# Attention phase: a third score bank in PSUM, with the reciprocal rows and the output projection sharing one bank on a new schedule

A Trainium2 kernel in raw Bass, reviewed for correctness before it was run.

## The reference

~~~python
import numpy as np
import jax
import jax.numpy as jnp
def _softmax(x, axis=-1):
    return jax.nn.softmax(x, axis=axis)
def _gelu(x):
    return jax.nn.gelu(x, approximate=True)
def _silu(x):
    return jax.nn.silu(x)
def _sigmoid(x):
    return jax.nn.sigmoid(x)
def _layernorm(x, axis=-1, eps=1e-05):
    m = jnp.mean(x, axis=axis, keepdims=True)
    v = jnp.var(x, axis=axis, keepdims=True)
    return (x - m) / jnp.sqrt(v + eps)
def _scatter_add(tgt, idx, src, axis=0):
    return tgt.at[idx].add(src)
def _segment_sum(src, seg, n):
    return jax.ops.segment_sum(src, seg, n)
kernel_name = 'mk_recurrent_d1_jaxref_r4_1e742a'
def setup_inputs(seed: int=0):
    np.random.seed(seed)
    _w = jnp.asarray
    def _L0_attn_setup():
        import jax, jax.numpy as jnp
        import numpy as np
        H = 16
        E = 256
        D = E // H
        M = 256
        EPS = 1e-12
        key = jax.random.key(seed)
        ks = jax.random.split(key, 12)
        s = 0.02
        B, S = (8, 256)
        return {'hidden_states': jax.random.normal(ks[0], (B, S, E), jnp.float32), 'Wq': jax.random.normal(ks[1], (E, E), jnp.float32) * s, 'bq': jnp.zeros((E,), jnp.float32), 'Wk': jax.random.normal(ks[2], (E, E), jnp.float32) * s, 'bk': jnp.zeros((E,), jnp.float32), 'Wv': jax.random.normal(ks[3], (E, E), jnp.float32) * s, 'bv': jnp.zeros((E,), jnp.float32), 'dist_emb': jax.random.normal(ks[4], (2 * M - 1, D), jnp.float32) * s, 'Wo': jax.random.normal(ks[5], (E, E), jnp.float32) * s, 'bo': jnp.zeros((E,), jnp.float32), 'ln_gamma': jnp.ones((E,), jnp.float32), 'ln_beta': jnp.zeros((E,), jnp.float32)}
    _L0_attn_in = _L0_attn_setup()
    def _L0_ffn_setup():
        import jax, jax.numpy as jnp
        import numpy as np
        TOP_K = 2
        EPS = 1e-05
        def layer_norm(x, g, b):
            mu = jnp.mean(x, axis=-1, keepdims=True)
            var = jnp.mean(jnp.square(x - mu), axis=-1, keepdims=True)
            return (x - mu) * jax.lax.rsqrt(var + EPS) * g + b
        key = jax.random.key(seed)
        ks = jax.random.split(key, 12)
        B, S, D, F, E = (2, 512, 256, 1024, 8)
        std = 0.02
        return {'x': jax.random.normal(ks[0], (B, S, D), jnp.float32), 'g1': jnp.ones((D,), jnp.float32), 'be1': jnp.zeros((D,), jnp.float32), 'mix_w': jax.random.normal(ks[1], (D, D), jnp.float32) * std, 'mix_b': jnp.zeros((D,), jnp.float32), 'g2': jnp.ones((D,), jnp.float32), 'be2': jnp.zeros((D,), jnp.float32), 'router_w': jax.random.normal(ks[2], (D, E), jnp.float32) * std, 'w1': jax.random.normal(ks[3], (E, D, F), jnp.float32) * std, 'b1': jnp.zeros((E, F), jnp.float32), 'w2': jax.random.normal(ks[4], (E, F, D), jnp.float32) * std, 'b2': jnp.zeros((E, D), jnp.float32)}
    _L0_ffn_in = _L0_ffn_setup()
    _d = {'L0_attn_hidden_states': _L0_attn_in['hidden_states'], 'L0_attn_Wq': _L0_attn_in['Wq'], 'L0_attn_bq': _L0_attn_in['bq'], 'L0_attn_Wk': _L0_attn_in['Wk'], 'L0_attn_bk': _L0_attn_in['bk'], 'L0_attn_Wv': _L0_attn_in['Wv'], 'L0_attn_bv': _L0_attn_in['bv'], 'L0_attn_dist_emb': _L0_attn_in['dist_emb'], 'L0_attn_Wo': _L0_attn_in['Wo'], 'L0_attn_bo': _L0_attn_in['bo'], 'L0_attn_ln_gamma': _L0_attn_in['ln_gamma'], 'L0_attn_ln_beta': _L0_attn_in['ln_beta'], 'L0_ffn_g1': _L0_ffn_in['g1'], 'L0_ffn_be1': _L0_ffn_in['be1'], 'L0_ffn_mix_w': _L0_ffn_in['mix_w'], 'L0_ffn_mix_b': _L0_ffn_in['mix_b'], 'L0_ffn_g2': _L0_ffn_in['g2'], 'L0_ffn_be2': _L0_ffn_in['be2'], 'L0_ffn_router_w': _L0_ffn_in['router_w'], 'L0_ffn_w1': _L0_ffn_in['w1'], 'L0_ffn_b1': _L0_ffn_in['b1'], 'L0_ffn_w2': _L0_ffn_in['w2'], 'L0_ffn_b2': _L0_ffn_in['b2']}
    _x0 = _d['L0_attn_hidden_states']
    _d['L0_attn_hidden_states'] = jax.random.normal(jax.random.fold_in(jax.random.key(seed), 1), (8, 512, 256), dtype=_x0.dtype)
    del _x0
    return _d
def reference(L0_attn_hidden_states, L0_attn_Wq, L0_attn_bq, L0_attn_Wk, L0_attn_bk, L0_attn_Wv, L0_attn_bv, L0_attn_dist_emb, L0_attn_Wo, L0_attn_bo, L0_attn_ln_gamma, L0_attn_ln_beta, L0_ffn_g1, L0_ffn_be1, L0_ffn_mix_w, L0_ffn_mix_b, L0_ffn_g2, L0_ffn_be2, L0_ffn_router_w, L0_ffn_w1, L0_ffn_b1, L0_ffn_w2, L0_ffn_b2):
    def _L0_attn_ref(hidden_states, Wq, bq, Wk, bk, Wv, bv, dist_emb, Wo, bo, ln_gamma, ln_beta):
        import jax, jax.numpy as jnp
        import numpy as np
        H = 16
        E = 256
        D = E // H
        M = 256
        EPS = 1e-12
        B, S, _ = hidden_states.shape
        def heads(x):
            return x.reshape(B, S, H, D).transpose(0, 2, 1, 3)
        q = heads(hidden_states @ Wq + bq)
        k = heads(hidden_states @ Wk + bk)
        v = heads(hidden_states @ Wv + bv)
        scores = jnp.einsum('bhqd,bhkd->bhqk', q, k)
        pos_l = jnp.arange(S)[:, None]
        pos_r = jnp.arange(S)[None, :]
        dist_idx = pos_l - pos_r + M - 1
        pos_emb = dist_emb[dist_idx]
        rel_q = jnp.einsum('bhld,lrd->bhlr', q, pos_emb)
        rel_k = jnp.einsum('bhrd,lrd->bhlr', k, pos_emb)
        scores = (scores + rel_q + rel_k) / jnp.sqrt(jnp.asarray(D, scores.dtype))
        probs = jax.nn.softmax(scores, axis=-1)
        ctx = jnp.einsum('bhqk,bhkd->bhqd', probs, v)
        ctx = ctx.transpose(0, 2, 1, 3).reshape(B, S, E)
        h = ctx @ Wo + bo + hidden_states
        mu = jnp.mean(h, axis=-1, keepdims=True)
        var = jnp.mean(jnp.square(h - mu), axis=-1, keepdims=True)
        out = (h - mu) * jax.lax.rsqrt(var + EPS) * ln_gamma + ln_beta
        return out
    def _L0_ffn_ref(x, g1, be1, mix_w, mix_b, g2, be2, router_w, w1, b1, w2, b2):
        import jax, jax.numpy as jnp
        import numpy as np
        TOP_K = 2
        EPS = 1e-05
        def layer_norm(x, g, b):
            mu = jnp.mean(x, axis=-1, keepdims=True)
            var = jnp.mean(jnp.square(x - mu), axis=-1, keepdims=True)
            return (x - mu) * jax.lax.rsqrt(var + EPS) * g + b
        res = x
        n = layer_norm(x, g1, be1)
        x = res + n + (n @ mix_w + mix_b)
        res = x
        n = layer_norm(x, g2, be2)
        B, S, D = n.shape
        E = w1.shape[0]
        flat = n.reshape(-1, D)
        probs = jax.nn.softmax(flat @ router_w, axis=-1)
        topw, topi = jax.lax.top_k(probs, TOP_K)
        combine = jnp.sum(jax.nn.one_hot(topi, E, dtype=flat.dtype) * topw[..., None], axis=1)
        h = jax.nn.silu(jnp.einsum('td,edf->tef', flat, w1) + b1)
        y = jnp.einsum('tef,efd->ted', h, w2) + b2
        out = jnp.einsum('te,ted->td', combine, y)
        return res + out.reshape(B, S, D)
    x = L0_attn_hidden_states
    xn = _layernorm(x, axis=-1)
    s = _L0_attn_ref(xn, L0_attn_Wq, L0_attn_bq, L0_attn_Wk, L0_attn_bk, L0_attn_Wv, L0_attn_bv, L0_attn_dist_emb, L0_attn_Wo, L0_attn_bo, L0_attn_ln_gamma, L0_attn_ln_beta)
    g = _silu(_L0_ffn_ref(xn, L0_ffn_g1, L0_ffn_be1, L0_ffn_mix_w, L0_ffn_mix_b, L0_ffn_g2, L0_ffn_be2, L0_ffn_router_w, L0_ffn_w1, L0_ffn_b1, L0_ffn_w2, L0_ffn_b2))
    x = x + s * g
    return x
_drawn_inputs = setup_inputs
def setup_inputs(seed=0):
    import zlib
    import numpy as np
    out = dict(_drawn_inputs(seed))
    spreads = {'L0_attn_bq': (0.0, 0.8),
     'L0_attn_bk': (0.0, 0.8),
     'L0_attn_bv': (0.0, 0.565),
     'L0_attn_bo': (0.0, 0.1),
     'L0_attn_ln_gamma': (1.0, 0.2),
     'L0_attn_ln_beta': (0.0, 0.1),
     'L0_ffn_g1': (1.0, 0.2),
     'L0_ffn_be1': (0.0, 0.278),
     'L0_ffn_mix_b': (0.0, 0.328),
     'L0_ffn_g2': (1.0, 0.6),
     'L0_ffn_be2': (0.0, 0.8),
     'L0_ffn_b1': (0.0, 0.8),
     'L0_ffn_b2': (0.0, 0.8)}
    factors = {'L0_attn_Wq': 8.0,
     'L0_attn_Wk': 8.0,
     'L0_attn_Wv': 8.0,
     'L0_attn_dist_emb': 8.0,
     'L0_attn_Wo': 4.132,
     'L0_ffn_router_w': 6.881,
     'L0_ffn_w1': 8.0,
     'L0_ffn_w2': 7.85}
    for name, (base, spread) in spreads.items():
        noise = np.random.default_rng([zlib.crc32(name.encode()), seed]).standard_normal(out[name].shape)
        drawn = base * np.exp(spread * noise) if base else spread * noise
        out[name] = jnp.asarray(drawn.astype(out[name].dtype))
    for name, factor in factors.items():
        out[name] = (out[name] * factor).astype(out[name].dtype)
    return out
~~~

## The kernel before

This version passed the check below.

Parts that the change does not touch are left out, as marked.

~~~python
from contextlib import ExitStack
import concourse.bass as bass
from concourse import mybir
F32 = mybir.dt.float32
BF16 = mybir.dt.bfloat16
I32 = mybir.dt.int32
FR = mybir.dt.float32r
ALU = mybir.AluOpType
ACT = mybir.ActivationFunctionType
AX = mybir.AxisListType
P = 128
B, S, E = 8, 512, 256
H, D = 16, 16
M_POS = 256
NE, F = 8, 1024
TOPK = 2
BH = B * H
ST = S // P
NT = B * ST
KC = E // P
FC = F // P
PARTS = 3
TB = 128
TB_SHIFT = 7
NBLK = TOPK * B * S // TB + NE - 1
SPOTS = 8
FIRST_REL = 10
LAST_REL = 68
REPACKS = (2, 1, 2, 1, 2)
PAIRS = [(0, 2), (1, 1), (2, 0), (0, 1), (1, 0), (0, 0)]
RUNS = [[(0, 0, 48), (48, 0, 32), (80, 0, 16)], [(0, 48, 48), (48, 64, 32), (80, 80, 16)]]
KS = D * len(PAIRS)
SPREAD = [[(0, 4, 0, 32), (1, 4, 0, 32), (2, 8, 32, 16), (6, 8, 0, 16)], [(0, 4, 48, 32), (1, 4, 64, 32), (2, 8, 80, 16), (6, 8, 80, 16)]]
WIN = 2 * S
LT = 4
TILE = S // LT
UN = 8
UNITS = TILE // UN
PIECE = 16
PIECES = TILE // PIECE
KRING = 5
SRING = 6
PITCH = S * S + 1024
EPS_LN, EPS_ATT = 1e-5, 1e-12
SM_SCALE = float(D) ** -0.5
CAP = B * S + TB
ROWS = NE * CAP + (NBLK - TOPK * B * S // TB) * TB
# ... lines 48 to 77 left out
PAIR = 2 * ST
PRING = 3
ZRING = 3
BY_ACT, BY_DVE = (0, 1, 2, 3, 5, 7), (4, 6)
def project(nc, t, keep):
    with ExitStack() as ctx:
        def sb(name, shape, dt=F32):
            return ctx.enter_context(nc.sbuf_tensor(name, shape, dt))
        def sem(name):
            return ctx.enter_context(nc.semaphore(name))
        ident, tabq, tabk = keep["ident"], keep["tabq"], keep["tabk"]
        xn, xnT, wvm, rms2 = keep["xn"], keep["xnT"], keep["wvm"], keep["rms2"]
        turned = [ctx.enter_context(nc.psum_tensor(f"turned{i}", [P, S], F32)) for i in range(2)]
        prod = [ctx.enter_context(nc.psum_tensor(f"qk_product{i}", [P, S], F32)) for i in range(4)]
        once = ctx.enter_context(nc.psum_tensor("once", [P, 2, E], F32))
# ... lines 93 to 118 left out
        def _(sp):
# ... lines 120 to 148 left out
            for b in range(B):
                for k, done in enumerate((s_p0, s_p1, s_p2)):
                    sp.wait_ge(done, 4 * (b + 1) if k == 0 else b + 1)
                    for c in range(4):
                        at = b * H + (c % 2) * (H // KC)
# ... lines 154 to 295 left out
        def _(pe):
# ... lines 297 to 304 left out
            def product(b, c):
                w = (wq, wk)[c // 2]
                if c == 0:
                    pe.wait_ge(s_ta, (b + 1) * KC)
                after(pe, s_r, (b - 1) * 4 + c + 1 if b else 0)
                for k in range(KC):
                    last = nc.tensor.matmul(prod[c][:], w[:, k, (c % 2) * P:(c % 2 + 1) * P], xnT[:, b, k],
                                            start=(k == 0), stop=(k == KC - 1))
                last.then_inc(s_qk, 1)
            turn(0)
            pe.wait_ge(s_wqk, 16 * 3)
            for b in range(B):
# ... lines 317 to 321 left out
                if b == 0:
                    pe.wait_ge(s_w, 16 * 5)
                    pe.wait_ge(s_setup, 2 + KC)
                    for i, w in enumerate((mix, wo)):
                        for k in range(KC):
                            last = nc.tensor.matmul(once[:, i], spread[:, i, k], w[:, k], start=(k == 0), stop=(k == KC - 1))
                    last.then_inc(s_once, 1)
def route(nc, t, keep):
    with ExitStack() as ctx:
        def sb(name, shape, dt=F32):
            return ctx.enter_context(nc.sbuf_tensor(name, shape, dt))
        def sem(name):
            return ctx.enter_context(nc.semaphore(name))
# ... lines 335 to 339 left out
        vm = [ctx.enter_context(nc.psum_tensor(f"v_mix{i}", [P, 2 * E], F32)) for i in range(4)]
        turned = [ctx.enter_context(nc.psum_tensor(f"z_turned{i}", [P, S], F32)) for i in range(2)]
        lg = ctx.enter_context(nc.psum_tensor("logits", [P, PAIR, NE], F32))
        cnt = ctx.enter_context(nc.psum_tensor("counts", [P, 2, NE], F32))
# ... lines 344 to 382 left out
        s_ba, s_bd, s_bs = sem("by_row_by_act"), sem("by_row_by_dve"), keep["stack_stored"]
        block = ctx.enter_context(nc.Block())
        def repack_done(eng, b):
            if b in BY_ACT:
                eng.wait_ge(s_ba, 2 * BY_ACT.index(b) + 2)
            else:
                eng.wait_ge(s_bd, BY_DVE.index(b) + 1)
        def repacked(b, h, n):
# ... lines 391 to 510 left out
        def _(dve):
# ... lines 512 to 570 left out
            def place_pair(p):
# ... lines 572 to 574 left out
                if p == 0:
                    nc.vector.tensor_copy(total[:], here[0][:]).then_inc(s_tot, 1)
                else:
                    nc.vector.tensor_tensor(total[:], total[:], here[p % 2][:], ALU.add).then_inc(s_tot, 1)
                then(nc.vector.tensor_tensor(base[:], cnt[:, 0], first_row[:], ALU.add))
# ... lines 580 to 591 left out
            def finish():
# ... lines 593 to 609 left out
                v.did(nc.vector.memset(fresh_f[:, 0:2], 1.0))
                then(nc.vector.tensor_scalar(owner_f[:], owner_f[:], float(NE - 1), None, ALU.min))
                v.did(nc.vector.tensor_copy(owner[:], owner_f[:]))
                then(nc.vector.tensor_tensor(fresh_f[:, 2:NBLK], owner_f[:, 2:NBLK], owner_f[:, 0:NBLK - 2], ALU.not_equal))
# ... lines 614 to 664 left out
            for b in BY_DVE[1:]:
                repack(b)
        @block.tensor
        def _(pe):
            def v_and_mix(b, i):
# ... lines 670 to 672 left out
                for k in range(KC):
                    last = nc.tensor.matmul(vm[i][:], xnT[:, b, k, i * P:(i + 1) * P], wvm[:, k],
                                            start=(k == 0), stop=(k == KC - 1))
                last.then_inc(s_vm, 1)
            def turn(b):
                pe.wait_ge(s_z, (b + 1) * ST)
                after(pe, s_za, b * KC)
                for k in range(KC):
                    for i in range(ST):
                        last = nc.tensor.transpose(turned[k][:, i * P:(i + 1) * P], z[b // 2 % ZRING][:, b % 2 * ST + i, k * P:(k + 1) * P], ident[:])
                    last.then_inc(s_tz, 1)
            def logits(b):
# ... lines 685 to 687 left out
                for i in range(ST):
                    for k in range(KC):
                        last = nc.tensor.matmul(lg[:, b % 2 * ST + i], zT[:, k, i * P:(i + 1) * P], rw[:, k],
                                                start=(k == 0), stop=(k == KC - 1))
                last.then_inc(s_lg, 1)
# ... lines 693 to 698 left out
            def counts(p):
                pe.wait_ge(s_one, 1)
                pe.wait_ge(s_here, p + 1)
                after(pe, s_slot, p)
                last = nc.tensor.matmul(cnt[:, 0], tri[:], here[p % 2][:], start=True, stop=(p == 0))
                if p:
                    pe.wait_ge(s_tot, p)
                    last = nc.tensor.matmul(cnt[:, 0], ones[:], total[:], start=False, stop=True)
                last.then_inc(s_cnt, 1)
            for b in range(4):
# ... lines 709 to 724 left out
            pe.wait_ge(s_slot, B // 2)
            nc.tensor.matmul(cnt[:, 1], ones[:], total[:], start=True, stop=True).then_inc(s_cnt, 1)
def experts(nc, t, keep, sems):
    with ExitStack() as ctx:
        def sb(name, shape, dt=F32):
            return ctx.enter_context(nc.sbuf_tensor(name, shape, dt))
        def sem(name):
            return sems.enter_context(nc.semaphore(name))
        ident, owner, tabq, tabk = keep["ident"], keep["owner"], keep["tabq"], keep["tabk"]
        row_of, cols, fresh = keep["row_of"], keep["cols"], keep["fresh"]
        up = [ctx.enter_context(nc.psum_tensor(f"up{i}", [P, FC // 2, TB], F32)) for i in range(2)]
        dn = ctx.enter_context(nc.psum_tensor("dn", [P, E], F32))
        tp = ctx.enter_context(nc.psum_tensor("tp", [P, KC, TB], F32))
        rl = [ctx.enter_context(nc.psum_tensor(f"rl{i}", [P, 2, 512], F32)) for i in range(2)]
# ... lines 739 to 766 left out
        TILES = LT * LT
        PER_PIECE = PIECE // UN
        def step(n):
# ... lines 770 to 773 left out
            if tile + 1 < TILES:
                return (1, tile, k // 2, n % 2) if k % 2 == 0 else (0, tile + 1, k // 2, n % 2)
            return 1, tile, k, n % 2
        STEP_OF = {step(n)[:3]: n for n in range(TILES * 2 * UNITS)}
        def square(tile):
            return both[:] if tile % 2 else both[:].rearrange("p s l -> p l s")
        def due(jb, spot):
            x, total, spots = (jb - FIRST_REL) * SPOTS + spot, TILES * 2 * UNITS, (LAST_REL - FIRST_REL) * SPOTS
# ... lines 782 to 796 left out
        def sync(sp):
            def load_k(x):
                after(sp, s_kp, (x - KRING + 1) * PER_PIECE)
                tile, p = x // PIECES, x % PIECES
                for at, row, n in RUNS[1]:
                    src = t["stack"][tile % LT].rearrange("q d l h -> (q d) l h")[row:row + n, p * PIECE:(p + 1) * PIECE]
                    sp.dma_start(kst[x % KRING][at:at + n], src).then_inc(s_kl[x % KRING], 16)
            def load_q(lt, p):
# ... lines 805 to 823 left out
            for tile in range(TILES):
                for u in range(UNITS):
                    n = tile * UNITS + u
                    sp.wait_ge(s_qa, n + 1)
                    at = (tile % LT * LT + tile // LT) * TILE * TILE + u * UN * TILE
                    sp.dma_start(t["rel"][:, at:at + UN * TILE], out[n % SRING][:].rearrange("p u s -> p (u s)")).then_inc(s_os[n % SRING], 16)
                    x = ((tile + 1) * UNITS + u) // PER_PIECE - 1 + KRING
                    if u % PER_PIECE == 0 and x < TILES * PIECES:
                        load_k(x)
                    if tile % LT == LT - 1 and tile + 1 < TILES and u % PER_PIECE == PER_PIECE - 1:
                        load_q(tile // LT + 1, u // PER_PIECE)
            rel_stored(sp)
        def gpsimd(pool):
# ... lines 837 to 874 left out
        def scalar(act):
            def relative(jb, spot):
                for side, tile, u, r in due(jb, spot):
                    if side == 0:
                        act.wait_ge(s_kp, tile * UNITS + u + 1)
                        if tile == 0 and u == 0:
                            act.wait_ge(s_bs, 16 * 2)
                        if tile:
                            act.wait_ge(s_qa, (tile - 1) * UNITS + u + 1)
                        if tile % 2:
                            dst, src = both[:, :, u * UN:(u + 1) * UN], rl[r][:].rearrange("p a (b l) -> p l (a b)", l=TILE)
                        else:
                            dst, src = both[:, u * UN:(u + 1) * UN], rl[r][:].rearrange("p a (b l) -> p (a b) l", l=TILE)
                        nc.scalar.copy(dst, src).then_inc(s_kc, 1)
# ... lines 889 to 900 left out
        def vector(dve):
# ... lines 902 to 919 left out
            for jb in range(NBLK):
# ... lines 921 to 932 left out
                nc.vector.tensor_tensor(yo[slot][:], dn[:], b2[slot], ALU.add).then_inc(s_y, 1)
        def tensor(pe):
            def relative(jb, spot):
                for side, tile, u, r in due(jb, spot):
                    lt, rt, n = tile // LT, tile % LT, tile * UNITS + u
                    x = tile * PIECES + u // PER_PIECE
                    if side == 0:
                        if u % PER_PIECE == 0:
                            pe.wait_ge(s_kl[x % KRING], (x // KRING + 1) * 16 * len(RUNS[0]))
                    else:
                        if u % PER_PIECE == 0 and rt == 0:
                            pe.wait_ge(s_ql[u // PER_PIECE], (lt + 1) * 16 * len(RUNS[0]))
                    if STEP_OF[side, tile, u] >= 2:
                        was, its_tile, its_u, _ = step(STEP_OF[side, tile, u] - 2)
                        pe.wait_ge((s_kc, s_qa)[was], its_tile * UNITS + its_u + 1)
                    for i in range(UN):
                        at = u * UN + i
                        dst = rl[r][:, i // 4, i % 4 * TILE:(i % 4 + 1) * TILE]
                        if side == 0:
                            lhs = kst[x % KRING][:, at % PIECE]
                            rhs = tabk[:, bass.ds((S - 1) - (rt * TILE + at) + lt * TILE, TILE)]
                        else:
                            lhs = qst[:, at // PIECE, at % PIECE]
                            rhs = tabq[:, bass.ds((S - 1) - (lt * TILE + at) + rt * TILE, TILE)]
                        last = nc.tensor.matmul(dst, lhs, rhs, start=True, stop=True)
                    last.then_inc((s_kp, s_qp)[side], 1)
            def turn_rows(jb):
# ... lines 960 to 962 left out
                for k in range(KC):
                    last = nc.tensor.transpose(tp[:, k], xr[slot][:, k * P:(k + 1) * P], ident[:])
                last.then_inc(s_tp, 1)
            turn_rows(0)
            for jb in range(NBLK):
# ... lines 968 to 970 left out
                for f in range(FC):
                    if f % (FC // 2) == 0:
                        after(pe, s_h, (jb - 1) * FC + f + FC // 2)
                    for c in range(KC):
                        mm = nc.tensor.matmul(up[f // (FC // 2)][:, f % (FC // 2)], w1[slot][:, c, f * P:(f + 1) * P], xT[slot][:, c],
                                              start=(c == 0), stop=(c == KC - 1))
                    if f % (FC // 2) == FC // 2 - 1:
# ... lines 978 to 984 left out
                for f in range(FC):
                    pe.wait_ge(s_h, jb * FC + f + 1)
                    mm = nc.tensor.matmul(dn[:], hid[:, f], w2[slot][:, f], start=(f == 0), stop=(f == FC - 1))
                    if f == FC - 1:
                        mm.then_inc(s_dn, 1)
                    if f % 2:
                        relative(jb, SPOTS // 2 + f // 2)
        return dict(sync=sync, gpsimd=gpsimd, scalar=scalar, vector=vector, tensor=tensor, rel_stored=rel_stored, y_stored=y_stored,
                    products_read=products_read, gaps_cleared=gaps_cleared)
def attention(nc, t, keep, sems, before):
    with ExitStack() as ctx:
        def sb(name, shape, dt=F32):
            return ctx.enter_context(nc.sbuf_tensor(name, shape, dt))
        def sem(name):
            return sems.enter_context(nc.semaphore(name))
        ident, slots, pair_w = keep["ident"], keep["slots"], keep["pair_w"]
        HG = 4
        NG = H // HG
        GROUPS = B * NG
        HEADS = B * H
        AHEAD = 2
        NO = 2
        OCTETS = B * NO
        PROJECTS, LAST_PROJECTS = (4, 5, 6, 7, 9, 10, 11, 12), (4, 5, 5, 6, 7, 7, 8, 8)
        sc = [ctx.enter_context(nc.psum_tensor(f"sc{i}", [P, S], F32)) for i in range(2)]
        pt = [ctx.enter_context(nc.psum_tensor(f"pt{i}", [P, S], F32)) for i in range(2)]
        cx = [ctx.enter_context(nc.psum_tensor(f"cx{i}", [P, S], F32)) for i in range(2)]
        rows_ps = ctx.enter_context(nc.psum_tensor("recip_rows_ps", [P, S], F32))
        wo_ps = ctx.enter_context(nc.psum_tensor("wo_ps", [P, 2, E], F32))
        wo = sb("wo_sb", [P, NO, E])
        gb = sb("gamma_beta", [P, 2, E])
        bo, one_row = keep["bo"], keep["tabq"][0:1, 0:2 * P].bitcast(F32)
        room = keep["square"][:].rearrange("p a b -> p (a b)").rearrange("p (n x) -> p n x", n=2 * HG)
        rq = [room[:, i].rearrange("p (c x) -> p c x", c=LT) for i in range(HG)]
        sm = [room[:, HG + i].rearrange("p (t s) -> p t s", t=ST) for i in range(HG)]
        rows = [keep["late_by_head"][i][:].rearrange("k h l -> k (h l)").rearrange("k (n g s) -> k n g s", n=2, g=HG) for i in range(2)]
        qs, ks = [r[:, 0] for r in rows], [r[:, 1] for r in rows]
        vc = sb("values", [P, ST, 2 * HG * D])
        vs = [sb(f"vs{i}", [P, ST, 2 * HG * 2 * D]) for i in range(2)]
        least = sb("row_least", [P, HG, ST])
        pT = [sb(f"probsT{i}", [P, HG, ST, S]) for i in range(2)]
        es = sb("exp_sum", [P, 2, ST, 2 * HG])
        er = sb("exp_recip", [P, ST * 2 * HG])
        ex = sb("recip_spread", [P, 2, ST, P])
        rc = sb("recip_rows", [P, S])
        cT = [sb(f"ctxT{i}", [P, NO, S]) for i in range(2)]
        xo = sb("xo", [P, ST, E])
        xx = sb("xx", [P, ST, E])
        hh = sb("hh", [P, ST, E])
        oo = sb("oo", [P, ST, E])
        ax = [sb(f"x1_back{i}", [P, ST, E]) for i in range(2)]
# ... lines 1036 to 1042 left out
        s_gap, s_vp = sem("value_gaps_cleared"), sem("values_spread")
        s_sc, s_su, s_e = sem("scores_done"), sem("scores_taken"), sem("exp_done")
        s_pt, s_pa, s_pd = sem("probs_turned"), sem("probsT_by_act"), sem("probsT_by_dve")
        s_cx, s_inv, s_er = sem("group_ctx_done"), sem("sums_inverted"), sem("recips_spread")
        s_bc, s_rc, s_ct = sem("recip_rows_done"), sem("recip_rows_taken"), sem("ctxT_ready")
        s_wo, s_hh, s_st = sem("wo_done"), sem("out_summed"), sem("out_stat_steps")
        s_seed, s_norm, s_pl = sem("root_seeded"), sem("out_normed"), sem("pool_steps")
        s_pre, s_fin, s_end = sem("last_prepared"), sem("last_finished"), sem("last_stored")
# ... lines 1051 to 1055 left out
        def sync(sp):
            def load_qk(g):
                i = g % 2
                after(sp, s_sc, (g - 1) * HG * ST)
                for dst, side in ((qs, 0), (ks, 1)):
                    for at, apart, row, n in SPREAD[side]:
                        src = t["parts"].rearrange("q d h s -> (q d) h s")[row:row + n, g * HG:(g + 1) * HG]
# ... lines 1063 to 1065 left out
            for g in range(GROUPS):
# ... lines 1067 to 1069 left out
                for j in range(HG):
                    n = g * HG + j
                    after(sp, s_su, (n - HG + 1) * ST)
                    src = t["rel"][n, 0:S * S].rearrange("(c p x) -> p c x", c=LT, p=P)
                    for c in range(0, LT, 2):
                        sp.dma_start(rq[j][:, c:c + 2], src[:, c:c + 2]).then_inc(s_rq[j], 16)
                    if n == HG - 1:
# ... lines 1077 to 1079 left out
                        sp.dma_start(gb[:], t["ln"].partition_broadcast(P)).then_inc(s_const, 16)
                    if (j == 2 and g % 2 == 0 and g) or n == HG - 1:
                        o, cols = g // 2, 2 * HG * D
                        after(sp, s_vp, 2 * o)
                        src = t["va"][b * S:(b + 1) * S].rearrange("(t p) e -> p t e", p=P)
                        sp.dma_start(vc[:], src[:, :, o % NO * cols:(o % NO + 1) * cols]).then_inc(s_vl, 16)
            for half in range(2):
                sp.wait_ge(s_fin, 2 * half + 2)
                dst = t["out"][(B - 1) * S:B * S].rearrange("(p t) e -> p t e", t=ST)
                sp.dma_start(dst[:, 2 * half:2 * half + 2], hh[:, 2 * half:2 * half + 2]).then_inc(s_end, 16)
            sp.wait_ge(s_end, 32)
        def gpsimd(pool):
            for i in range(2):
                nc.gpsimd.memset(vs[i][:], 0.0).then_inc(s_gap, 1)
            def spread(o):
                pool.wait_ge(s_vl, (o + 1) * 16)
                if o < 2:
                    pool.wait_ge(s_gap, o + 1)
                else:
                    pool.wait_ge(s_cx, 2 * (o - 1))
                for q in range(2):
# ... lines 1101 to 1126 left out
            def finish(b):
# ... lines 1128 to 1139 left out
                for i in range(ST):
                    nc.gpsimd.tensor_scalar(oo[:, i], hh[:, i], mv[:, i, 0:1], work[:, 2, i:i + 1],
                                            ALU.subtract, ALU.mult).then_inc(s_norm, 1)
                pool.wait_ge(s_norm, (b + 1) * ST)
# ... lines 1144 to 1162 left out
            def reload(b):
                after(pool, s_hh, 2 * b)
                pool.dma_start(xo[:], t["xn"][b * S:(b + 1) * S].rearrange("(p t) e -> p t e", t=ST)).then_inc(s_xo, 16)
                pool.dma_start(xx[:], t["x"][b * S:(b + 1) * S].rearrange("(p t) e -> p t e", t=ST)).then_inc(s_xx, 16)
            for b in range(B):
# ... lines 1168 to 1184 left out
        def scalar(act):
            def exponent(n, i):
                g, j = n // HG, n % HG
                if j == 0 and i == 0 and g % 2 == 0:
                    after(act, s_er, g // 2 - 1)
                act.wait_ge(s_su, n * ST + i + 1)
                nc.scalar.activation(sm[j][:, i], sm[j][:, i], ACT.Exp, bias=least[:, j, i:i + 1], scale=-1.0,
                                     accum_out=es[:, g // 2 % 2, i, 2 * j + g % 2:2 * j + g % 2 + 1]).then_inc(s_e, 1)
            def take(n, r):
                if n % HG == 0 and r == 0:
                    after(act, s_cx, n // HG - 1)
                act.wait_ge(s_pt, n * ST + r + 1)
# ... lines 1197 to 1200 left out
            for n in range(AHEAD):
                for i in range(ST):
                    exponent(n, i)
            for n in range(HEADS):
                for i in range(ST):
                    if i % 2 == 0:
                        take(n, i)
                    if n + AHEAD < HEADS:
                        exponent(n + AHEAD, i)
                if n % H == 13:
                    gate(n // H)
        def vector(dve):
            nc.vector.memset(one_row[:], 1.0).then_inc(s_zero, 1)
            def score(n, i):
                j = n % HG
                if i == 0:
                    dve.wait_ge(s_rq[j], (n // HG + 1) * 16 * 2)
                    after(dve, s_pt, (n - HG + 1) * ST)
                dve.wait_ge(s_sc, n * ST + i + 1)
                nc.vector.memset(spare[:, i:i + 1], 0.0)
                nc.vector.tensor_tensor_reduce(sm[j][:, i].rearrange("p (c s) -> p c s", c=LT), sc[i % 2][:].rearrange("p (c s) -> p c s", c=LT),
                                               rq[j][:, :, i * TILE:(i + 1) * TILE], -SM_SCALE, 3.0e38,
                                               ALU.add, ALU.min, least[:, j, i:i + 1]).then_inc(s_su, 1)
            def take(n, r):
                if n % HG == 0 and r == 1:
                    after(dve, s_cx, n // HG - 1)
                dve.wait_ge(s_pt, n * ST + r + 1)
                nc.vector.tensor_copy(turned(n // HG, n % HG, r), pt[r % 2][:]).then_inc(s_pd, 1)
            def recips(o):
                after(dve, s_bc, o - 1)
                dve.wait_ge(s_e, (o + 1) * 2 * HG * ST)
                nc.vector.reciprocal(er[:], es[:, o % 2].rearrange("p t h -> p (t h)")).then_inc(s_inv, 1)
                dve.wait_ge(s_inv, o + 1)
                nc.vector.tensor_copy(ex[:, o % 2].rearrange("p t (h k) -> p (t h) k", k=D),
                                      er[:].unsqueeze(2).to_broadcast([P, ST * 2 * HG, D])).then_inc(s_er, 1)
            def take_recips(o):
                dve.wait_ge(s_bc, o + 1)
                after(dve, s_ct, o)
                nc.vector.tensor_copy(rc[:], rows_ps[:]).then_inc(s_rc, 1)
            def scale_ctx(o):
                b = o // NO
                dve.wait_ge(s_cx, 2 * o + 2)
                dve.wait_ge(s_rc, o + 1)
                after(dve, s_wo, (b - 1) * 2)
                nc.vector.tensor_tensor(cT[b % 2][:, o % NO], cx[o % 2][:], rc[:], ALU.mult).then_inc(s_ct, 1)
            def add_rest(b, half):
                dve.wait_ge(s_wo, b * 2 + half + 1)
                if half == 0:
                    dve.wait_ge(s_xo, (b + 1) * 16)
                    after(dve, s_norm, b * ST)
                nc.vector.tensor_tensor(hh[:, 2 * half:2 * half + 2], wo_ps[:], xo[:, 2 * half:2 * half + 2], ALU.add).then_inc(s_hh, 1)
            stat = Steps(dve, s_st, 0, at=0)
            def statistics(b, half):
                dve.wait_ge(s_hh, b * 2 + half + 1)
                for i in range(2 * half, 2 * half + 2):
                    stat.did(nc.vector.bn_stats(st[:, i], hh[:, i]))
                stat.settle()
                nc.vector.memset(spare[:, ST:ST + 1], 0.0)
                for i in range(2 * half, 2 * half + 2):
                    stat.did(nc.vector.bn_aggr(mv[:, i], st[:, i]))
                stat.settle()
            def seed(b):
                ve, a, y = (work[:, i] for i in range(3))
                stat.did(nc.vector.tensor_scalar(ve, mv[:, :, 1], EPS_ATT, None, ALU.add))
                stat.settle()
                stat.did(nc.vector.tensor_scalar(a.bitcast(I32), ve.bitcast(I32), 1, None, ALU.logical_shift_right))
                stat.settle()
                nc.vector.tensor_scalar(y.bitcast(I32), a.bitcast(I32), -1, 0x5F3759DF, ALU.mult, ALU.add).then_inc(s_seed, 1)
            def finish_last():
# ... lines 1270 to 1272 left out
                for i in range(ST):
                    stat.did(nc.vector.scalar_tensor_tensor(hh[:, i], hh[:, i], mv[:, i, 0:1], gain[:, i], ALU.subtract, ALU.mult))
                dve.wait_ge(s_seed, B)
                for _ in range(3):
# ... lines 1277 to 1280 left out
                    stat.did(nc.vector.tensor_scalar(a, a, -0.5, 1.5, ALU.mult, ALU.add))
                    stat.settle()
                    stat.did(nc.vector.tensor_tensor(y, y, a, ALU.mult))
                    stat.settle()
                for i in range(ST):
                    nc.vector.scalar_tensor_tensor(hh[:, i], hh[:, i], y[:, i:i + 1], rest[:, i], ALU.mult, ALU.add).then_inc(s_fin, 1)
            for n in range(AHEAD):
                for i in range(ST):
                    score(n, i)
            for n in range(HEADS):
                b, h, g, j = n // H, n % H, n // HG, n % HG
                for i in range(ST):
                    if n + AHEAD < HEADS:
                        score(n + AHEAD, i)
                    if i % 2:
                        take(n, i)
                    if j == 3 and i == 3 and g and g % 2 == 0:
                        scale_ctx(g // 2 - 1)
                if j == 0 and g and g % 2 == 0:
                    take_recips(g // 2 - 1)
                if j == 2 and g % 2:
                    recips(g // 2)
                adds, stats, seeds = ((7, 12), (9, 13), 14) if b + 1 < B else ((6, 8), (7, 9), 10)
                if b and h in adds:
                    add_rest(b - 1, adds.index(h))
                if b and h in stats:
                    statistics(b - 1, stats.index(h))
                if b and h == seeds:
                    seed(b - 1)
            take_recips(OCTETS - 1)
            scale_ctx(OCTETS - 1)
            for half in range(2):
                add_rest(B - 1, half)
                statistics(B - 1, half)
            seed(B - 1)
            finish_last()
        def tensor(pe):
            before["products_read"](pe)
            def score(n, i):
                g, j = n // HG, n % HG
                if j == 0 and i == 0:
                    pe.wait_ge(s_qk[g % 2], (g // 2 + 1) * 16 * 2 * len(SPREAD[0]))
                after(pe, s_su, n * ST + i - 1)
                nc.tensor.matmul(sc[i % 2][:], qs[g % 2][:, j].rearrange("k (p t) -> k t p", t=ST)[:, i], ks[g % 2][:, j], start=True,
                                 stop=True).then_inc(s_sc, 1)
            def turn(n, r):
                if r == 0:
                    pe.wait_ge(s_e, (n + 1) * ST)
                after(pe, (s_pa, s_pd)[r % 2], n * 2 + r // 2)
                for i in range(ST):
                    last = nc.tensor.transpose(pt[r % 2][:, i * P:(i + 1) * P], sm[n % HG][:, i, r * P:(r + 1) * P], ident[:])
                last.then_inc(s_pt, 1)
            def context(g, r):
                o = g // 2
                if r == 0:
                    pe.wait_ge(s_pa, (g + 1) * HG * 2)
                    pe.wait_ge(s_pd, (g + 1) * HG * 2)
                    if g % 2 == 0:
                        pe.wait_ge(s_vp, 2 * (o + 1))
                        after(pe, s_ct, o - 1)
                for k in range(HG):
                    v = vs[o % 2][:, r, (g % 2 * HG + k) * 2 * D:(g % 2 * HG + k + 1) * 2 * D]
                    last = nc.tensor.matmul(cx[o % 2][32 * k:32 * (k + 1)], v, turned(g, k, r), start=(r == 0 and g % 2 == 0),
                                            stop=(r == ST - 1 and g % 2 == 1), skip_group_check=True)
                if r == ST - 1:
                    last.then_inc(s_cx, 1)
            def recip_rows(o):
                pe.wait_ge(s_er, o + 1)
                after(pe, s_rc, o)
                for i in range(ST):
                    last = nc.tensor.matmul(rows_ps[:, i * P:(i + 1) * P], ex[:, o % 2, i], ident[:],
                                            start=True, stop=True, skip_group_check=True)
                last.then_inc(s_bc, 1)
            def project(b, i, half):
                if half == 0:
                    if i == 0:
                        pe.wait_ge(s_const, 32)
                        pe.wait_ge(s_zero, 1)
                        pe.wait_ge(s_ct, (b + 1) * NO)
                    if i % 2 == 0:
                        after(pe, s_hh, b * 2 + i // 2)
                for k in (half,):
                    last = nc.tensor.matmul(wo_ps[:, i % 2], cT[b % 2][:, k, i * P:(i + 1) * P], wo[:, k],
                                            start=(k == 0), stop=False, skip_group_check=True)
                if half:
                    last = nc.tensor.matmul(wo_ps[:, i % 2], one_row[:], bo[0:1], start=False, stop=True, skip_group_check=True)
                if half and i % 2:
                    last.then_inc(s_wo, 1)
            for n in range(AHEAD):
                for i in range(ST):
                    score(n, i)
            for n in range(HEADS):
                b, h, g, j = n // H, n % H, n // HG, n % HG
                for i in range(ST):
                    if n + AHEAD < HEADS:
                        score(n + AHEAD, i)
                    turn(n, i)
                    if i == 1 and g:
                        context(g - 1, j)
                if j == 3 and g % 2:
                    recip_rows(g // 2)
                for step in range(2 * ST):
                    if b and h == (PROJECTS if b + 1 < B else LAST_PROJECTS)[step]:
                        project(b - 1, step // 2, step % 2)
            for i in range(ST):
                context(GROUPS - 1, i)
            for i in range(ST):
                for half in range(2):
                    project(B - 1, i, half)
        return dict(sync=sync, gpsimd=gpsimd, scalar=scalar, vector=vector, tensor=tensor)
def program(nc, t):
    with ExitStack() as ctx:
        def sb(name, shape, dt=F32):
            return ctx.enter_context(nc.sbuf_tensor(name, shape, dt))
        keep = {
            "ident": sb("ident", [P, P]),
            "cols": sb("cols_sb", [P, 5, KC]),
            "tabq": sb("tabq", [KS, WIN], BF16),
            "tabk": sb("tabk", [KS, WIN], BF16),
# ... lines 1400 to 1402 left out
            "stack_stored": ctx.enter_context(nc.semaphore("stack_stored")),
        }
        with nc.sbuf_tensor("owner", [P, NBLK], I32) as owner, nc.sbuf_tensor("fresh", [P, NBLK], I32) as fresh, \
                nc.sbuf_tensor("row_of", [P, NBLK], I32) as row_of:
            blocks = dict(keep, owner=owner, fresh=fresh, row_of=row_of)
            with nc.sbuf_tensor("xn_all", [P, NT, E], F32) as xn, nc.sbuf_tensor("xnT_all", [P, B, KC, S], F32) as xnT, \
                    nc.sbuf_tensor("wv_mix", [P, KC, 2 * E], F32) as wvm, nc.sbuf_tensor("rms2", [P, NT], F32) as rms2, \
                    nc.sbuf_tensor("tri_sb", [P, P], F32) as tri, nc.sbuf_tensor("router_sb", [P, KC, NE], F32) as rw, \
                    nc.sbuf_tensor("first_row", [P, NE], F32) as first_row, nc.sbuf_tensor("turn_no", [P, NBLK], F32) as turn_no, \
                    nc.sbuf_tensor("cvec", [P, E], F32) as cvec:
# ... lines 1413 to 1415 left out
            with nc.sbuf_tensor("late_by_head0", [P, H, 2 * TILE], BF16) as late0, nc.sbuf_tensor("late_by_head1", [P, H, 2 * TILE], BF16) as late1, \
                    nc.sbuf_tensor("square", [P, TILE, TILE], F32) as both, ExitStack() as sems:
                shared = dict(blocks, late_by_head=(late0, late1), square=both)
                moe = experts(nc, t, shared, sems)
                att = attention(nc, t, shared, sems, moe)
                block = sems.enter_context(nc.Block())
                @block.sync
                def _(sp):
# ... lines 1424 to 1434 left out
                def _(dve):
                    moe["vector"](dve)
                    att["vector"](dve)
                @block.tensor
                def _(pe):
                    moe["tensor"](pe)
                    att["tensor"](pe)
def kernel(**inputs):
    import numpy as np
# ... lines 1444 to 1457 left out
    arrays = {
# ... lines 1459 to 1472 left out
        "tabq": np.tile(tabq, (len(PAIRS), 1)), "tabk": np.tile(tabk, (len(PAIRS), 1)),
# ... lines 1474 to 1477 left out
    for name, v in arrays.items():
        v = np.ascontiguousarray(v)
        ins[f"in_{name}"] = v
        t[name] = nc.dram_tensor(f"in_{name}", v.shape, mybir.dt.from_np(v.dtype), kind="ExternalInput").ap()
    for name, shape, dt in (("parts", (2 * PARTS, D, BH, S), BF16), ("stack", (LT, 2 * PARTS, D, TILE, BH), BF16),
# ... lines 1483 to 1485 left out
        t[name] = nc.dram_tensor(f"scratch_{name}", shape, dt).ap()
    t["out"] = nc.dram_tensor("out_0", (B * S, E), F32, kind="ExternalOutput").ap()
# ... lines 1488 to 1491 left out
~~~

## The change

The attention loop gets three rotating PSUM banks for scores instead of two, so that TensorE can run further ahead of the VectorE pass that adds the relative terms. The bank is freed by making `wo_ps` a two-half view of `rows_ps`, since the reciprocal rows and the output projection need not be live together. `recip_rows` moves to the start of the next octet, and `take_recips`, already there, moves one head later. The projection, add and statistics slots move around them, and new waits on `s_hh` and `s_rc` hand the shared bank back and forth.

~~~diff
--- before.py
+++ after.py
@@ -1004,14 +1004,15 @@
         HEADS = B * H
         AHEAD = 2
         NO = 2
         OCTETS = B * NO
-        PROJECTS, LAST_PROJECTS = (4, 5, 6, 7, 9, 10, 11, 12), (4, 5, 5, 6, 7, 7, 8, 8)
-        sc = [ctx.enter_context(nc.psum_tensor(f"sc{i}", [P, S], F32)) for i in range(2)]
+        PROJECTS, LAST_PROJECTS = (4, 5, 6, 7, 10, 11, 12, 13), (4, 4, 5, 5, 6, 6, 7, 7)
+        SCORES = 3
+        sc = [ctx.enter_context(nc.psum_tensor(f"sc{i}", [P, S], F32)) for i in range(SCORES)]
         pt = [ctx.enter_context(nc.psum_tensor(f"pt{i}", [P, S], F32)) for i in range(2)]
         cx = [ctx.enter_context(nc.psum_tensor(f"cx{i}", [P, S], F32)) for i in range(2)]
         rows_ps = ctx.enter_context(nc.psum_tensor("recip_rows_ps", [P, S], F32))
-        wo_ps = ctx.enter_context(nc.psum_tensor("wo_ps", [P, 2, E], F32))
+        wo_ps = rows_ps[:].rearrange("p (i e) -> p i e", i=2)
         wo = sb("wo_sb", [P, NO, E])
         gb = sb("gamma_beta", [P, 2, E])
         bo, one_row = keep["bo"], keep["tabq"][0:1, 0:2 * P].bitcast(F32)
         room = keep["square"][:].rearrange("p a b -> p (a b)").rearrange("p (n x) -> p n x", n=2 * HG)
@@ -1217,9 +1218,9 @@
                     dve.wait_ge(s_rq[j], (n // HG + 1) * 16 * 2)
                     after(dve, s_pt, (n - HG + 1) * ST)
                 dve.wait_ge(s_sc, n * ST + i + 1)
                 nc.vector.memset(spare[:, i:i + 1], 0.0)
-                nc.vector.tensor_tensor_reduce(sm[j][:, i].rearrange("p (c s) -> p c s", c=LT), sc[i % 2][:].rearrange("p (c s) -> p c s", c=LT),
+                nc.vector.tensor_tensor_reduce(sm[j][:, i].rearrange("p (c s) -> p c s", c=LT), sc[(n * ST + i) % SCORES][:].rearrange("p (c s) -> p c s", c=LT),
                                                rq[j][:, :, i * TILE:(i + 1) * TILE], -SM_SCALE, 3.0e38,
                                                ALU.add, ALU.min, least[:, j, i:i + 1]).then_inc(s_su, 1)
             def take(n, r):
                 if n % HG == 0 and r == 1:
@@ -1247,9 +1248,9 @@
                 dve.wait_ge(s_wo, b * 2 + half + 1)
                 if half == 0:
                     dve.wait_ge(s_xo, (b + 1) * 16)
                     after(dve, s_norm, b * ST)
-                nc.vector.tensor_tensor(hh[:, 2 * half:2 * half + 2], wo_ps[:], xo[:, 2 * half:2 * half + 2], ALU.add).then_inc(s_hh, 1)
+                nc.vector.tensor_tensor(hh[:, 2 * half:2 * half + 2], wo_ps, xo[:, 2 * half:2 * half + 2], ALU.add).then_inc(s_hh, 1)
             stat = Steps(dve, s_st, 0, at=0)
             def statistics(b, half):
                 dve.wait_ge(s_hh, b * 2 + half + 1)
                 for i in range(2 * half, 2 * half + 2):
@@ -1295,13 +1296,13 @@
                     if i % 2:
                         take(n, i)
                     if j == 3 and i == 3 and g and g % 2 == 0:
                         scale_ctx(g // 2 - 1)
-                if j == 0 and g and g % 2 == 0:
+                if j == 1 and g and g % 2 == 0:
                     take_recips(g // 2 - 1)
                 if j == 2 and g % 2:
                     recips(g // 2)
-                adds, stats, seeds = ((7, 12), (9, 13), 14) if b + 1 < B else ((6, 8), (7, 9), 10)
+                adds, stats, seeds = ((7, 13), (9, 14), 14) if b + 1 < B else ((5, 7), (6, 8), 9)
                 if b and h in adds:
                     add_rest(b - 1, adds.index(h))
                 if b and h in stats:
                     statistics(b - 1, stats.index(h))
@@ -1319,10 +1320,10 @@
             def score(n, i):
                 g, j = n // HG, n % HG
                 if j == 0 and i == 0:
                     pe.wait_ge(s_qk[g % 2], (g // 2 + 1) * 16 * 2 * len(SPREAD[0]))
-                after(pe, s_su, n * ST + i - 1)
-                nc.tensor.matmul(sc[i % 2][:], qs[g % 2][:, j].rearrange("k (p t) -> k t p", t=ST)[:, i], ks[g % 2][:, j], start=True,
+                after(pe, s_su, n * ST + i - SCORES + 1)
+                nc.tensor.matmul(sc[(n * ST + i) % SCORES][:], qs[g % 2][:, j].rearrange("k (p t) -> k t p", t=ST)[:, i], ks[g % 2][:, j], start=True,
                                  stop=True).then_inc(s_sc, 1)
             def turn(n, r):
                 if r == 0:
                     pe.wait_ge(s_e, (n + 1) * ST)
@@ -1346,8 +1347,9 @@
                     last.then_inc(s_cx, 1)
             def recip_rows(o):
                 pe.wait_ge(s_er, o + 1)
                 after(pe, s_rc, o)
+                after(pe, s_hh, o - 1)
                 for i in range(ST):
                     last = nc.tensor.matmul(rows_ps[:, i * P:(i + 1) * P], ex[:, o % 2, i], ident[:],
                                             start=True, stop=True, skip_group_check=True)
                 last.then_inc(s_bc, 1)
@@ -1358,8 +1360,9 @@
                         pe.wait_ge(s_zero, 1)
                         pe.wait_ge(s_ct, (b + 1) * NO)
                     if i % 2 == 0:
                         after(pe, s_hh, b * 2 + i // 2)
+                        pe.wait_ge(s_rc, min(2 * (b + 1) + i // 2, OCTETS))
                 for k in (half,):
                     last = nc.tensor.matmul(wo_ps[:, i % 2], cT[b % 2][:, k, i * P:(i + 1) * P], wo[:, k],
                                             start=(k == 0), stop=False, skip_group_check=True)
                 if half:
@@ -1376,10 +1379,12 @@
                         score(n + AHEAD, i)
                     turn(n, i)
                     if i == 1 and g:
                         context(g - 1, j)
-                if j == 3 and g % 2:
-                    recip_rows(g // 2)
+                if j == 0 and g and g % 2 == 0:
+                    recip_rows(g // 2 - 1)
+                if n == HEADS - 1:
+                    recip_rows(OCTETS - 1)
                 for step in range(2 * ST):
                     if b and h == (PROJECTS if b + 1 < B else LAST_PROJECTS)[step]:
                         project(b - 1, step // 2, step % 2)
             for i in range(ST):
~~~

## The check

The check is the build for the chip, then a run in the instruction-level simulator with its race detector on. The run must end, and the outputs must be finite and agree with the reference within bounds. The ways it can end:

A. it passes
B. a data race: two accesses to the same memory (SBUF, PSUM or DRAM) that nothing orders, a PSUM bank conflict among them
C. a semaphore race: a wait that different increments can meet, or an increment or clear that is not ordered with a wait and can change what the wait sees
D. deadlock or hang: instructions wait on each other for ever, whether the build finds the cycle, the simulator stops, or the run times out
E. NaN or inf turns up in an output or on the way
F. wrong values: finite, but they differ from the reference by more than the check allows
G. a read of memory that was never written or still holds another tile's data, or an access out of bounds
H. the build refuses the kernel: no space, an operand or instruction that the hardware rules do not allow, or a check of the builder such as low-precision accumulation
I. the chip stops the program with an error

## The review, before the run

**PSUM space and views.** `sc` 3, `pt` 2, `cx` 2 and `rows_ps` 1 make 8 banks. `rows_ps[:].rearrange("p (i e) -> p i e", i=2)` gives [128, 2, 256], the old `wo_ps` shape. Safe.

**Score ring.** With m = n*ST+i, TensorE writes `sc[m % 3]` after `s_su >= m-2`, which means score m-3, the last user of that bank, has been read. VectorE uses the same index after `s_sc >= m+1`. Safe.

**Handover from the experts.** `sc2` now lies where other expert products were. `before["products_read"](pe)` runs first. Its body is not shown, so a small risk remains.

**Accumulation groups in the shared bank.** A projection pair is never split by `recip_rows`: slots 4–7 and 10–13 lie around h=8. The start on half 1 of the bank comes after half 0 has had its bias matmul. Safe.

**`recip_rows`, waiting for the projection's reader.**
- At h=8 of batch b, o=2b. The last projection was pair 0 of b-1, which needs `s_hh` = 2b-1 = o-1. Good.
- At h=0, o=2b-1. The need is 2b-2 = o-1. Good.
- For o=14 both pairs of batch 6 come earlier under `LAST_PROJECTS`, so 14 is needed but the wait asks for 13. By then TensorE's score(122,3) has waited for `s_su >= 489`. VectorE raises that only after `add_rest(6,1)` in its program order, so order holds indirectly.

**`project`, waiting for the reciprocal's reader.** The wait is `pe.wait_ge(s_rc, min(2 * (b + 1) + i // 2, OCTETS))`, where b is the projected batch. Only `take_recips` raises `s_rc`, once per octet.
- Batches 0–5, i=0 at h=4 of the next batch: asks for 2(b+1). The latest `recip_rows` is 2(b+1)-1, so the count is reachable.
- Batches 0–5, i=2 at h=10: asks for 2(b+1)+1. `recip_rows(2(b+1))` was issued at h=8 and `take_recips` runs at h=9. Reachable.
- Batch 7, after the loop: clamped to 16. `recip_rows(15)` was issued at n=127 and `take_recips(15)` follows VectorE's loop. Reachable.
- Batch 6 is projected inside b=7, where `LAST_PROJECTS` is `(4, 4, 5, 5, 6, 6, 7, 7)`. Step 4 is i=2, half 0, at h=6, so n=118. It waits for `s_rc >= min(14+1, 16) = 15`.

The fifteenth increment comes from `take_recips(14)`. VectorE reaches it at j=1 of g=30, n=121, and there it first waits `s_bc >= 15`. That increment belongs to `recip_rows(14)`, which TensorE issues under `if j == 0 and g and g % 2 == 0`, at g=30, n=120. That is two heads after the wait at n=118, in the same in-order TensorE stream.

At n=118, `s_rc` can be at most 14. TensorE waits for an increment that depends on its own later instruction. VectorE, ScalarE and the queues then run out of scores and turned probabilities. Nothing else raises `s_rc`, so the cycle is closed.

The formula assumes that a `recip_rows` stands between the two pairs. This is true of `PROJECTS` but not of `LAST_PROJECTS`, and the clamp to `OCTETS` repairs only batch 7. For batch 6, i=2, the right count is 14.

**Rest of the schedule.** `scale_ctx(o)` at n=8(o+1)+3 follows `take_recips(o)` at n=8(o+1)+1. `recips(o)` at n=8o+6 precedes `recip_rows(o)` at n=8o+8. Statistics and seed at h=14 run in the right order. The later reuse of `ex` and `er` is covered by `s_bc`. No numerics change.

Least trust: the `s_rc` wait in `project` for b=6, i=2.

Chances: A 2%, B 4%, C 1%, D 90%, E 0.5%, F 1%, G 0.5%, H 1%, I 0%.

Forecast: D.

## The result

The version deadlocked.

~~~text
DeadlockException: Deadlock detected!
simulate(): machine quiescent with 53 timeline(s) still parked — deadlock:
  core 0 I-12852: parked on SemWait { wait: SyncWait { sync_type: semaphore, id: 225, ant_name: Some("probs_turned"), wait_mode: sem_ge_imm, wait_value: Some(477), wait_reg: None }, receive_overhead_ns: 8 }
  core 0 I-12854: parked on DeviceAcquire { device: Engine { engine: Activation, component: WAIT_STAGE }, role: OTHER, parts: DeviceParts { mask: 65535, mode: 0 } }
  core 0 I-12856: parked on DeviceAcquire { device: Engine { engine: Activation, component: WAIT_STAGE }, role: OTHER, parts: DeviceParts { mask: 65535, mode: 0 } }
  core 0 I-12858: parked on DeviceAcquire { device: Engine { engine: Activation, component: WAIT_STAGE }, role: OTHER, parts: DeviceParts { mask: 65535, mode: 0 } }
  core 0 I-12860: parked on DeviceAcquire { device: Engine { engine: Activation, component: WAIT_STAGE }, role: OTHER, parts: DeviceParts { mask: 65535, mode: 0 } }
  core 0 I-12862: parked on DeviceAcquire { device: Engine { engine: Activation, component: WAIT_STAGE }, role: OTHER, parts: DeviceParts { mask: 65535, mode: 0 } }
  core 0 I-12864: parked on DeviceAcquire { device: Engine { engine: Activation, component: WAIT_STAGE }, role: OTHER, parts: DeviceParts { mask: 65535, mode: 0 } }
  core 0 I-17015: parked on SemWait { wait: SyncWait { sync_type: semaphore, id: 222, ant_name: Some("scores_done"), wait_mode: sem_ge_imm, wait_value: Some(485), wait_reg: None }, receive_overhead_ns: 7 }
  core 0 I-17016: parked on DeviceAcquire { device: Engine { engine: DVE, component: WAIT_STAGE }, role: OTHER, parts: DeviceParts { mask: 65535, mode: 0 } }
  core 0 I-17018: parked on DeviceAcquire { device: Engine { engine: DVE, component: WAIT_STAGE }, role: OTHER, parts: DeviceParts { mask: 65535, mode: 0 } }
  core 0 I-17019: parked on DeviceAcquire { device: Engine { engine: DVE, component: WAIT_STAGE }, role: OTHER, parts: DeviceParts { mask: 65535, mode: 0 } }
  core 0 I-17021: parked on DeviceAcquire { device: Engine { engine: DVE, component: WAIT_STAGE }, role: OTHER, parts: DeviceParts { mask: 65535, mode: 0 } }
  core 0 I-17023: parked on DeviceAcquire { device: Engine { engine: DVE, component: WAIT_STAGE }, role: OTHER, parts: DeviceParts { mask: 65535, mode: 0 } }
  core 0 I-17024: parked on DeviceAcquire { device: Engine { engine: DVE, component: WAIT_STAGE }, role: OTHER, parts: DeviceParts { mask: 65535, mode: 0 } }
[cut]
~~~

## The repair

A later version passed the same check. Against the failing version:

~~~diff
--- before.py
+++ after.py
@@ -1355,19 +1355,19 @@
                 last.then_inc(s_bc, 1)
             def project(b, i, half):
                 if half == 0:
                     if i == 0:
                         pe.wait_ge(s_const, 32)
                         pe.wait_ge(s_zero, 1)
                         pe.wait_ge(s_ct, (b + 1) * NO)
                     if i % 2 == 0:
                         after(pe, s_hh, b * 2 + i // 2)
-                        pe.wait_ge(s_rc, min(2 * (b + 1) + i // 2, OCTETS))
+                        pe.wait_ge(s_rc, min(2 * (b + 1) + (i // 2 if b + 2 < B else 0), OCTETS))
                 for k in (half,):
                     last = nc.tensor.matmul(wo_ps[:, i % 2], cT[b % 2][:, k, i * P:(i + 1) * P], wo[:, k],
                                             start=(k == 0), stop=False, skip_group_check=True)
                 if half:
                     last = nc.tensor.matmul(wo_ps[:, i % 2], one_row[:], bo[0:1], start=False, stop=True, skip_group_check=True)
                 if half and i % 2:
                     last.then_inc(s_wo, 1)
             for n in range(AHEAD):
                 for i in range(ST):
~~~

## Why

**The lines.** The change turns `wo_ps` into a view of `rows_ps` and adds a wait to `project`:

`pe.wait_ge(s_rc, min(2 * (b + 1) + i // 2, OCTETS))`

It also moves the producer to `if j == 0 and g and g % 2 == 0: recip_rows(g // 2 - 1)`, and the reader to `if j == 1 and g and g % 2 == 0: take_recips(g // 2 - 1)`. The term `i // 2` assumes that one octet's reciprocal rows pass through the bank between the two pairs of a batch.

With `PROJECTS = (4, 5, 6, 7, 10, 11, 12, 13)` that holds. The pairs lie on either side of h = 8, where `recip_rows` runs. With `LAST_PROJECTS = (4, 4, 5, 5, 6, 6, 7, 7)` both pairs end before h = 8.

**The cycle, in code order.** Batch 6 is projected while b = 7.
- Waiter: step 4 (i = 2, half 0) runs at h = 6, so n = 7*16 + 6 = 118. It waits for `s_rc >= min(2*7 + 1, 16) = 15`.
- Holder: `take_recips(o)` alone raises `s_rc`, at n = 8(o+1) + 1 for o up to 14 and after the loop for o = 15. `take_recips(13)` at n = 113 makes it 14. `take_recips(14)` comes at n = 121 and first waits for `s_bc >= 15`.
- That count comes from `recip_rows(14)`, which TensorE issues at n = 120. In TensorE's own stream this is after the wait at n = 118.

TensorE therefore waits for an increment that needs its own later instruction.

**The message fits this place.**
- VectorE waits for `scores_done` 485. In `score(n, i)` the value is n*4 + i + 1, so this is `score(121, 0)`. With `AHEAD = 2`, TensorE issues it first thing at n = 119.
- ScalarE waits for `probs_turned` 477, which is `take(119, 0)`, also fed by TensorE at n = 119.
- Before `score(121, 0)`, VectorE ran `take(118, 3)`, so 476 had arrived. TensorE had finished the inner loop of n = 118 and had not issued the scores of n = 119.

Only the projection steps lie between those points. Their other wait, `after(pe, s_hh, b * 2 + i // 2)`, asks for 13. `add_rest(6, 0)` gives it at h = 5 (n = 117), which VectorE had passed. `score(121, 0)` itself could not have blocked either: it asks for `s_su >= 482`, and VectorE had finished `score(120, 3)`, which is 484. What is left is the `s_rc` wait.

**The repair.** Its one changed line replaces `i // 2` by `(i // 2 if b + 2 < B else 0)`.
- Batches 0–5 keep their values.
- Batch 6 waits for 14 at both pairs.
- Batch 7 waits for 16, as the clamp already gave.

Fourteen is the exact handover. The last `recip_rows` before either pair of batch 6 is number 13, at n = 112, and `take_recips(13)` is its reader. The wait still guards the shared bank and no longer asks for an increment from the future. This is a cure, and the later version passed the same check.

**Not settled.** The listing is cut before any TensorE entry, so that engine's parked wait is inferred from the two printed counts. The body of `after` is not shown; it is read here as a `wait_ge` that is skipped for non-positive values.

## On a chip

The same hang would be expected on a chip, since TensorE's wait needs an increment that only its own later matmuls lead to; this rests on the code. The Trainium skill's "Debugging Trainium Hangs" names unsatisfiable semaphore waits as a cause of kernel hangs, and such a run would end at the execution timeout; not run on a chip.

## The review in hindsight

The review was right, in cause, place and letter. The deciding step was evaluating the new `s_rc` wait for each projected batch under the schedule that batch really uses: "Step 4 is i=2, half 0, at h=6, so n=118. It waits for `s_rc >= min(14+1, 16) = 15`." It then followed that count back through `take_recips(14)` to `recip_rows(14)` at n = 120 and placed it behind the wait in the same stream.

The printed counts agree. VectorE stopped at `scores_done` 485 and ScalarE at `probs_turned` 477, both of which TensorE would first supply at n = 119. The review's correct count of 14 for batch 6 is the value the repaired line gives.

Its other doubtful place, the weak `after(pe, s_hh, o - 1)` at o = 14, was closed by way of `score(122,3)`. The passing repair leaves that line as it is.

## What to carry to other kernels

When a wait value is a closed formula over loop indices, evaluate it for every trip against the number of increments issued before it, the last trips and any special schedule table included. When two uses are folded into one buffer, write out the order of writers and readers for each schedule; a count that fits one interleaving can ask for a future increment in another. For a wait on a different engine's semaphore, follow the increment back to see whether it depends on a later instruction of the waiting engine. A clamp to the final total need not protect the trips before the last.
